# A change to a kernel

A Trainium2 kernel in raw Bass. Each change is traced through the code before it is run; then its result is given, and at the end why.

## The inputs

From the reference program:

~~~python
kernel_name = 'mk_prb_d1_jaxref_r8_58dbd1'
_drawn_inputs = setup_inputs
def setup_inputs(seed: int=0):
    np.random.seed(seed)
    _w = jnp.asarray
    def _L0_attn_setup():
        import jax, jax.numpy as jnp
        import numpy as np
        import math
        H = 16
        EPS = 1e-05
        key = jax.random.key(seed)
        ks = jax.random.split(key, 4)
        B, T, D = (2, 256, 128)
        s = 1.0 / math.sqrt(D)
        return {'x': jax.random.normal(ks[0], (B, T, D), dtype=jnp.float32), 'ln_g': jnp.ones((D,), jnp.float32), 'ln_b': jnp.zeros((D,), jnp.float32), 'Wq': jax.random.normal(ks[1], (D, D), jnp.float32) * s, 'bq': jnp.zeros((D,), jnp.float32), 'Wk': jax.random.normal(ks[2], (D, D), jnp.float32) * s, 'bk': jnp.zeros((D,), jnp.float32), 'Wv': jax.random.normal(ks[3], (D, D), jnp.float32) * s, 'bv': jnp.zeros((D,), jnp.float32)}
    _L0_attn_in = _L0_attn_setup()
    def _L0_ffn_setup():
        import jax, jax.numpy as jnp
        import numpy as np
        B, S, DIM = (2, 256, 128)
        HID = 256
        E, NSH, TOPK = (8, 2, 2)
        def _ffn(x, w1, w2, w3):
            return jax.nn.silu(x @ w1.T) * (x @ w3.T) @ w2.T
        key = jax.random.key(seed)
        ks = jax.random.split(key, 8)
        sc = 0.02
        return {'x': jax.random.normal(ks[0], (B, S, DIM), jnp.float32), 'router_w': jax.random.normal(ks[1], (E, DIM), jnp.float32) * sc, 'expert_bias': jnp.zeros((E,), jnp.float32), 'w1': jax.random.normal(ks[2], (E, HID, DIM), jnp.float32) * sc, 'w3': jax.random.normal(ks[3], (E, HID, DIM), jnp.float32) * sc, 'w2': jax.random.normal(ks[4], (E, DIM, HID), jnp.float32) * sc, 'sw1': jax.random.normal(ks[5], (NSH, HID, DIM), jnp.float32) * sc, 'sw3': jax.random.normal(ks[6], (NSH, HID, DIM), jnp.float32) * sc, 'sw2': jax.random.normal(ks[7], (NSH, DIM, HID), jnp.float32) * sc}
    _L0_ffn_in = _L0_ffn_setup()
    _d = {'L0_attn_x': _L0_attn_in['x'], 'L0_attn_ln_g': _L0_attn_in['ln_g'], 'L0_attn_ln_b': _L0_attn_in['ln_b'], 'L0_attn_Wq': _L0_attn_in['Wq'], 'L0_attn_bq': _L0_attn_in['bq'], 'L0_attn_Wk': _L0_attn_in['Wk'], 'L0_attn_bk': _L0_attn_in['bk'], 'L0_attn_Wv': _L0_attn_in['Wv'], 'L0_attn_bv': _L0_attn_in['bv'], 'L0_ffn_router_w': _L0_ffn_in['router_w'], 'L0_ffn_expert_bias': _L0_ffn_in['expert_bias'], 'L0_ffn_w1': _L0_ffn_in['w1'], 'L0_ffn_w3': _L0_ffn_in['w3'], 'L0_ffn_w2': _L0_ffn_in['w2'], 'L0_ffn_sw1': _L0_ffn_in['sw1'], 'L0_ffn_sw3': _L0_ffn_in['sw3'], 'L0_ffn_sw2': _L0_ffn_in['sw2']}
    _x0 = _d['L0_attn_x']
    _d['L0_attn_x'] = jax.random.normal(jax.random.fold_in(jax.random.key(seed), 1), (16, 512, 128), dtype=_x0.dtype)
    del _x0
    return _d
def setup_inputs(seed=0):
    import zlib
    import numpy as np
    out = dict(_drawn_inputs(seed))
    spreads = {'L0_attn_ln_g': (1.0, 0.6),
     'L0_attn_ln_b': (0.0, 0.391),
     'L0_attn_bq': (0.0, 2.0),
     'L0_attn_bk': (0.0, 2.0),
     'L0_attn_bv': (0.0, 0.401),
     'L0_ffn_expert_bias': (0.0, 0.8)}
    factors = {'L0_ffn_router_w': 8.0,
     'L0_ffn_w1': 8.0,
     'L0_ffn_w3': 8.0,
     'L0_ffn_w2': 8.0,
     'L0_ffn_sw1': 4.926,
     'L0_ffn_sw3': 4.899,
     'L0_ffn_sw2': 4.91}
    for name, (base, spread) in spreads.items():
        noise = np.random.default_rng([zlib.crc32(name.encode()), seed]).standard_normal(out[name].shape)
        drawn = base * np.exp(spread * noise) if base else spread * noise
        out[name] = jnp.asarray(drawn.astype(out[name].dtype))
    for name, factor in factors.items():
        out[name] = (out[name] * factor).astype(out[name].dtype)
    return out
~~~

## The kernel

This version passes the check below. Parts that the changes do not touch are left out, as marked.

~~~python
from contextlib import ExitStack
import concourse.bass as bass
from concourse import mybir
F32 = mybir.dt.float32
F32R = mybir.dt.float32r
U32 = mybir.dt.uint32
ALU = mybir.AluOpType
ACT = mybir.ActivationFunctionType
AX_X = mybir.AxisListType.X
P = 128
EPS = 1e-5
TERMS = 4
# ... lines 13 to 19 left out
TOP_K = 2
BANKS = 3
FAR_BELOW = -3.0e38
def prenorm_attention_moe(nc, x, vecs, wqkv, experts, router, router_bias, rank, tile_no, tri, ident_in, out):
# ... lines 24 to 27 left out
    NB = T // P
    TB = B * NB
    HC = HID // P
    HEADS = 16
    DH = D // HEADS
    GROUPS = HEADS // GROUP
    SCALE = float(DH) ** -0.5
    ROWS = DH * TERMS
    G_ALL = B * GROUPS
    TILES = (TOP_K * B * T + E * (T - 1)) // T
    SPARE = TILES - TOP_K * B
    REGION = B * T + T
    SLOTS = E * REGION + SPARE * T
    assert D == P and ROWS * GROUP == P and T == 512 and B % 2 == 0 and GROUPS == 4 and NB == 4
    assert tile_no.shape[0] >= TILES >= B
    def scratch(name, shape):
        return nc.dram_tensor(name, shape, F32, kind="Internal").ap()
    slots_dram = scratch("slots_dram", [SLOTS, D])
    routed_dram = scratch("routed_dram", [TILES * T, D])
    base_dram = scratch("base_dram", [B, P, NB, D])
    with ExitStack() as outer:
        def keep(name, shape, dt):
            return outer.enter_context(nc.sbuf_tensor(name, shape, dt))
        ident = keep("ident", [P, P], F32)
        xn = keep("xn", [P, TB, D], F32)
        r2 = keep("r2", [P, TB], F32)
        picks = [keep(f"pick{k}", [P, TB], F32) for k in range(TOP_K)]
        slots = [keep(f"slot{k}", [P, TB], U32) for k in range(TOP_K)]
        tile_expert = keep("tile_expert", [P, TILES], U32)
        tile_slot = keep("tile_slot", [P, TILES], U32)
        logits = keep("logits", [P, TB, E], F32)
        rank8 = keep("rank8", [P, E], F32)
        numbers = keep("numbers", [P, TILES], F32)
        before = keep("before", [P, P], F32)
        ones = keep("ones", [P, P], F32)
        zeros = keep("zeros", [P, NB, D], F32)
        shared_w = keep("shared_w", [P, 1, 2, NE - E, 3 * HID], F32R)
        env = locals()
        with nc.sbuf_tensor("xnT", [P, B, T], F32) as xnT:
            route_block(nc, {**env, "xnT": xnT})
            shared_block(nc, {**env, "xnT": xnT})
        routed_block(nc, env)
        attention_block(nc, env)
def attention_block(nc, env):
    vecs, wqkv, out = (env[k] for k in ("vecs", "wqkv", "out"))
    B, T, D, NB, NE, HID, DH, HEADS, GROUPS, ROWS, G_ALL, SCALE = (
        env[k] for k in ("B", "T", "D", "NB", "NE", "HID", "DH", "HEADS", "GROUPS", "ROWS", "G_ALL", "SCALE"))
    routed_dram, base_dram, ident, xn_all, r2_all, picks, slots = (
        env[k] for k in ("routed_dram", "base_dram", "ident", "xn", "r2", "picks", "slots"))
    LAST_PREP = B - 2
    with ExitStack() as ctx:
        def sb(name, shape, dt):
            return ctx.enter_context(nc.sbuf_tensor(name, shape, dt))
        def sem(name):
            return ctx.enter_context(nc.semaphore(name))
        vec = sb("vec", [P, 5], F32)
        bq_scaled = sb("bq_scaled", [P, 1], F32)
        wp_raw = sb("wp_raw", [P, 3, D], F32)
        wp_hi = sb("wp_hi", [P, 3, D], F32R)
        wp_lo = sb("wp_lo", [P, 3, D], F32R)
        xn = sb("xn_tile", [P, 2, NB, D], F32)
        xa = sb("xa", [P, NB, D], F32)
        r2 = sb("r2_tile", [P, NB], F32)
        slot = sb("slot_tile", [P, TOP_K, NB], U32)
        pick = sb("pick_tile", [P, TOP_K, NB], F32)
        routed = sb("routed", [P, TOP_K, NB, D], F32)
        base = sb("base", [P, 2, NB, D], F32)
        total = sb("total", [P, 2, NB, D], F32)
        xaT = sb("xaT", [P, T], F32)
        xaT_hi = sb("xaT_hi", [P, T], F32R)
        xaT_lo = sb("xaT_lo", [P, T], F32R)
        qT = sb("qT", [P, T], F32)
        kT = sb("kT", [P, T], F32)
        vT = sb("vT", [P, T], F32)
        q_terms = sb("q_terms", [P, 2, TERMS, T], F32R)
        k_terms = sb("k_terms", [P, 2, TERMS, T], F32R)
        q_stack = sb("q_stack", [P, GROUPS, GROUP, T], F32R)
        k_stack = sb("k_stack", [P, GROUPS, T], F32R)
        v_one = sb("v_one", [P, 2, NB, HEADS, DH + 1], F32)
        maxima = sb("maxima", [P, 2, GROUP * NB], F32)
        shift = sb("shift", [GROUP * NB, 2, P], F32R)
# ... lines 109 to 115 stand in the diff
        ps_out = ctx.enter_context(nc.psum_tensor("ps_out", [P, T], F32))
        ps_misc = ctx.enter_context(nc.psum_tensor("ps_misc", [P, T], F32))
        params_loaded = sem("params_loaded")
        consts_ready = sem("consts_ready")
        pool_consts = sem("pool_consts")
        dve_cleared = sem("dve_cleared")
        xn_loaded = [sem("xn_loaded0"), sem("xn_loaded1")]
        r2_taken = sem("r2_taken")
        xa_ready = sem("xa_ready")
        picked = sem("picked")
        gathered = [sem("gathered0"), sem("gathered1")]
        base_loaded = [sem("base_loaded0"), sem("base_loaded1")]
        total_step = sem("total_step")
        total_stored = [sem("total_stored0"), sem("total_stored1")]
        misc_filled = sem("misc_filled")
        misc_emptied = sem("misc_emptied")
        xa_hi_ready = sem("xa_hi_ready")
        xa_lo_ready = sem("xa_lo_ready")
        hi_terms = sem("hi_terms")
        lo_terms = sem("lo_terms")
        stacks_loaded = [sem(f"stacks_loaded{g}") for g in range(GROUPS)]
        scores_ready = sem("scores_ready")
        maxima_ready = sem("maxima_ready")
        shift_loaded = sem("shift_loaded")
        scoresT_ready = sem("scoresT_ready")
        probs_ready = sem("probs_ready")
        pv_done = sem("pv_done")
        oT_ready = sem("oT_ready")
        recip_ready = sem("recip_ready")
        PARAM_DMAS = 2
        TOTAL = TOP_K + 3
        USES = 2 * GROUPS + 5
        block = ctx.enter_context(nc.Block())
        LEAD_USES = 10
        LEAD_M = 5
        PREP_BEFORE = (0, 1, 2, 4)
        def misc_before(b, g):
            if not isinstance(b, int):
                return b * USES + (LEAD_USES + 2 * g - 1 + PREP_BEFORE[g])
            G = b * GROUPS + g
            prep = 5 * min(b, LAST_PREP)
            if b < LAST_PREP:
                prep += PREP_BEFORE[g]
            elif b == LAST_PREP:
                prep += 1 if g else 0
            else:
                prep += 1
            return LEAD_USES + max(G - 1, 0) + min(G, G_ALL - 1) + prep
        def use_m(b, g):
            return misc_before(b, g)
        def use_t(b, g):
            last = isinstance(b, int) and b == B - 1 and g == GROUPS - 1
            return misc_before(b, g) + (0 if last else 1)
        def use_prep(b, g, n):
            first = isinstance(b, int) and b == 0 and g == 0
            return misc_before(b, g) + (1 if first else 2) + n
        def use_of(kind, n):
            lead = {"xa": 0, "q": 1, "k": 2, "v": 3, "vt": 4}[kind]
            if isinstance(n, int) and n == 0:
                return lead
            if kind == "vt":
                return use_prep(n - 1, 0, 0)
            if isinstance(n, int) and n == 1:
                return LEAD_M + 1 + lead
            g, k = {"xa": (1, 0), "q": (2, 0), "k": (2, 1), "v": (3, 0)}[kind]
            return use_prep(n - 2, g, k)
        def bank(g, par, k):
            ring = 2 * GROUPS * GROUP * NB
            at = (par * GROUPS + g) * GROUP * NB + k
            if at >= BANKS:
                return at % BANKS, BANKS
            last = max(v for v in range(ring) if v % BANKS == at)
            return at, at + ring - last
        def batches(eng, body):
            body(0, 0)
            body(1, 1)
            with eng.Fori(1, B // 2 - 1) as pair:
                body(pair * 2, 0)
                body(pair * 2 + 1, 1)
            body(B - 2, 0)
# ... lines 196 to 202 left out
        def has_next(b):
            return not isinstance(b, int) or b < B - 1
        def half(b, par):
            return b // 2 if isinstance(b, int) else (b - par) // 2
        @block.sync
        def _(sp):
            def load_xn(n, par):
                if not (isinstance(n, int) and n < 3):
                    sp.wait_ge(xa_ready, n - 1)
                src = xn_all[:, bass.ds(n * NB, NB), :]
                sp.dma_start(xn[:, par], src).then_inc(xn_loaded[par], 16)
            sp.dma_start(vec[:, :], vecs).then_inc(params_loaded, 16)
            sp.dma_start(wp_raw[:, :, :], wqkv).then_inc(params_loaded, 16)
            def load_base(n, par):
                if not (isinstance(n, int) and n < 2):
                    sp.wait_ge(total_step, (n - 1) * TOTAL)
                src = base_dram[n] if isinstance(n, int) else base_dram[bass.ds(n, 1)].rearrange("o p n d -> (o p) n d")
                sp.dma_start(base[:, par], src).then_inc(base_loaded[par], 16)
            def store_total(n, par):
                sp.wait_ge(total_step, n * TOTAL + TOTAL)
                dst = out[n] if isinstance(n, int) else out[bass.ds(n, 1)].rearrange("o t d -> (o t) d")
                sp.dma_start(dst.rearrange("(n p) d -> p n d", p=P), total[:, par]).then_inc(total_stored[par], 16)
            def load_stacks(n, par, g, freed):
                sp.wait_ge(lo_terms, n * 2 + 2)
                if freed is not None:
                    sp.wait_ge(scoresT_ready, freed)
                rows = GROUP * DH
                sp.dma_start(k_stack[:, g, :].bitcast(F32),
                             k_terms[g * rows:(g + 1) * rows, par].bitcast(F32)).then_inc(stacks_loaded[g], 16)
                for j in range(GROUP):
                    h = g * GROUP + j
                    sp.dma_start(q_stack[j * ROWS:(j + 1) * ROWS, g, j, :].bitcast(F32),
                                 q_terms[h * DH:(h + 1) * DH, par].bitcast(F32)).then_inc(stacks_loaded[g], 16)
            def load_shift(g, par, emptied):
                sp.wait_ge(misc_emptied, emptied)
                for j in range(GROUP):
                    row = j * ROWS + SHIFT_SLOT
                    sp.dma_start(q_stack[row:row + 1, g, j, :].bitcast(F32),
                                 shift[j * NB:(j + 1) * NB, par, :].bitcast(F32)).then_inc(shift_loaded, 16)
            load_xn(1, 1)
            load_base(0, 0)
            sp.wait_ge(pool_consts, 1)
            for g in range(GROUPS):
                if g < 2:
                    sp.wait_ge(dve_cleared, g + 1)
                else:
                    sp.wait_ge(pool_consts, g)
                load_stacks(0, 0, g, None)
            load_shift(0, 0, LEAD_M + 1)
            def body(b, par):
                for g in range(GROUPS):
                    G = b * GROUPS + g
                    if g == 0 and prepares(b):
                        load_xn(b + 2, par)
                    if not at_end(b, g):
                        load_shift((g + 1) % GROUPS, (g + 1) % 2, use_m(b, g) + 1)
                    if g == 1 and has_next(b):
                        load_base(b + 1, 1 - par)
                    if g == 2 and not (isinstance(b, int) and b == 0):
                        store_total(b - 1, 1 - par)
                    if has_next(b):
                        load_stacks(b + 1, 1 - par, g, (G + 1) * (GROUP * NB))
            batches(sp, body)
            store_total(B - 1, (B - 1) % 2)
            for stored in total_stored:
                sp.wait_ge(stored, 8 * B)
        @block.gpsimd
        def _(pool):
            def wide(v):
                return v.rearrange("p (n o) -> p n o", o=1).broadcast_to([P, NB, D])
            def take_r2(n):
                pool.tensor_copy(r2[:, :], r2_all[:, bass.ds(n * NB, NB)]).then_inc(r2_taken, 1)
            def scale_xn(n, par):
                pool.wait_ge(r2_taken, n)
                pool.wait_ge(misc_filled, use_of("xa", n - 1) + 1)
                pool.wait_ge(xn_loaded[par], (half(n, par) + par) * 16)
                pool.tensor_tensor(xa[:, :, :], xn[:, par], wide(r2[:, :]), ALU.mult).then_inc(xa_ready, 1)
            def take_picks(n):
                for k in range(TOP_K):
                    pool.tensor_copy(slot[:, k, :], slots[k][:, bass.ds(n * NB, NB)]).then_inc(picked, 1)
# ... lines 283 to 291 stand in the diff
            def add_up(n, par):
                step = n * TOTAL
                for k in range(TOP_K):
                    pool.wait_ge(gathered[k], n * (16 * NB) + 16 * NB)
                    pool.tensor_tensor(routed[:, k], routed[:, k], wide(pick[:, k, :]), ALU.mult).then_inc(total_step, 1)
                pool.wait_ge(base_loaded[par], (half(n, par) + 1) * 16)
                if not (isinstance(n, int) and n < 2):
                    pool.wait_ge(total_stored[par], half(n, par) * 16)
                pool.wait_ge(total_step, step + TOP_K)
                pool.tensor_tensor(total[:, par], routed[:, 0], routed[:, 1], ALU.add).then_inc(total_step, 1)
                pool.wait_ge(total_step, step + (TOP_K + 1))
                pool.tensor_tensor(total[:, par], total[:, par], base[:, par], ALU.add).then_inc(total_step, 1)
                last = misc_before(B - 1, GROUPS - 1) + 2 if isinstance(n, int) and n == B - 1 else use_t(n + 1, 0) + 1
                pool.wait_ge(misc_emptied, last)
                pool.wait_ge(total_step, step + (TOP_K + 2))
                pool.tensor_tensor(total[:, par], total[:, par], attn[:, par], ALU.add).then_inc(total_step, 1)
            def split_xa(n):
                pool.wait_ge(xa_hi_ready, n + 1)
                if not (isinstance(n, int) and n == 0):
                    pool.wait_ge(misc_filled, use_of("v", n - 1) + 1)
                pool.tensor_tensor(xaT_lo[:, :], xaT[:, :], xaT_hi[:, :].bitcast(F32),
                                   ALU.subtract).then_inc(xa_lo_ready, 1)
            def split_qk(n, par):
                pool.wait_ge(hi_terms, n * 2 + 1)
                pool.tensor_tensor(q_terms[:, par, LO_SLOT_Q, :], qT[:, :],
                                   q_terms[:, par, HI_SLOTS_Q[0], :].bitcast(F32), ALU.subtract).then_inc(lo_terms, 1)
                pool.wait_ge(hi_terms, n * 2 + 2)
                pool.tensor_tensor(k_terms[:, par, LO_SLOT_K, :], kT[:, :],
                                   k_terms[:, par, HI_SLOTS_K[0], :].bitcast(F32), ALU.subtract).then_inc(lo_terms, 1)
            pool.tensor_tensor(xa[:, :, :], xn_all[:, 0:NB, :], wide(r2_all[:, 0:NB]), ALU.mult).then_inc(xa_ready, 1)
            pool.memset(fence[:, :], 0.0)
            pool.memset(q_terms[:, :, SHIFT_SLOT, :].bitcast(F32), 0.0)
            pool.memset(k_terms[:, :, SHIFT_SLOT, :].bitcast(F32), 1.0).then_inc(pool_consts, 1)
            for n in range(2):
                if n:
                    take_r2(n)
                    scale_xn(n, n)
                pool.memset(q_stack[:, n + 2].bitcast(F32), 0.0).then_inc(pool_consts, 1)
                split_xa(n)
                if n == 0:
                    pool.wait_ge(pool_consts, 1)
                split_qk(n, n)
            def body(b, par):
                if not (isinstance(b, int) and b == 0):
                    take_picks(b - 1)
                if prepares(b):
                    take_r2(b + 2)
                if not (isinstance(b, int) and b == 0):
                    gather(b - 1)
                if prepares(b):
                    scale_xn(b + 2, par)
                if not (isinstance(b, int) and b == 0):
                    add_up(b - 1, 1 - par)
                if prepares(b):
                    split_xa(b + 2)
                    split_qk(b + 2, par)
            batches(pool, body)
            take_picks(B - 1)
            gather(B - 1)
            add_up(B - 1, (B - 1) % 2)
        @block.tensor
        def _(pe):
            def begin(use):
                if not (isinstance(use, int) and use == 0):
                    pe.wait_ge(misc_emptied, use)
            def turn_blocks(use, src):
                begin(use)
                for t in range(NB):
                    last = pe.transpose(ps_misc[:, t * P:(t + 1) * P], src[:, t, :], ident[:, :])
                last.then_inc(misc_filled, 1)
            def prep(kind, n):
                use = use_of(kind, n)
                if kind == "xa":
                    pe.wait_ge(xa_ready, n + 1)
                    turn_blocks(use, xa)
                elif kind == "vt":
                    pe.wait_ge(misc_emptied, use_of("v", n) + 1)
                    turn_blocks(use, vT[:, :].rearrange("p (n q) -> p n q", q=P))
                else:
                    w = "qkv".index(kind)
# ... lines 372 to 421 left out
            def body(b, par):
                for g in range(GROUPS):
# ... lines 424 to 429 left out
                    for m in range(NB):
# ... lines 431 to 436 left out
                        elif not at_start(b, g):
# ... lines 438 to 452 left out
        def _(act):
            act.wait_ge(params_loaded, 16 * PARAM_DMAS)
            def empty(kind, n):
# ... lines 456 to 462 left out
                elif kind == "q":
# ... lines 464 to 466 left out
                elif kind == "k":
# ... lines 468 to 509 left out
        def _(dve):
# ... lines 511 to 515 left out
            dve.tensor_scalar(bq_scaled[:, :], vec[:, 2:3], SCALE, None, ALU.mult)
# ... lines 517 to 536 left out
            def make_shift(use, par):
                dve.wait_ge(misc_filled, use + 1)
                dve.tensor_scalar(shift[:, par, :], ps_misc[0:GROUP * NB, 0:P], -1.0, None,
                                  ALU.mult).then_inc(misc_emptied, 1)
            def finish_output(use, G, g, par, b_before=None):
# ... lines 542 to 551 left out
                dve.tensor_tensor(dst, o[:, :, :, 0:DH], rb, ALU.mult).then_inc(misc_emptied, 1)
# ... lines 553 to 588 left out
def route_block(nc, env):
    x, router, router_bias, rank, tile_no, tri, ident_in = (
        env[k] for k in ("x", "router", "router_bias", "rank", "tile_no", "tri", "ident_in"))
    B, T, D, NB, TB, E, TILES = (env[k] for k in ("B", "T", "D", "NB", "TB", "E", "TILES"))
    slots_dram, ident, xn, r2, logits_all, rank8, numbers, before, ones, zeros, SPARE, SLOTS = (
        env[k] for k in ("slots_dram", "ident", "xn", "r2", "logits", "rank8", "numbers", "before", "ones", "zeros",
                         "SPARE", "SLOTS"))
# ... lines 596 to 600 left out
    with ExitStack() as ctx:
        def sb(name, shape, dt=F32):
            return ctx.enter_context(nc.sbuf_tensor(name, shape, dt))
# ... lines 604 to 723 left out
        def _(dve):
# ... lines 725 to 743 left out
            def coefficients(c):
# ... lines 745 to 747 left out
                dve.scalar_tensor_tensor(out=bias, in0=mean, scalar=-1.0, in1=r,
                                         op0=ALU.mult, op1=ALU.mult).then_inc(coef_step, 1)
                dve.wait_ge(coef_step, done + 3)
                dve.tensor_tensor(vr, var, r, ALU.mult).then_inc(coef_step, 1)
                dve.wait_ge(coef_step, done + 4)
                dve.tensor_tensor(vrr, vr, r, ALU.mult).then_inc(coef_step, 1)
                dve.wait_ge(coef_step, done + 5)
                dve.tensor_scalar(ve2, vrr, EPS, None, ALU.add).then_inc(coef_step, 1)
            def normalise(n):
                dve.wait_ge(coef_step, n // CHUNK * COEF + 3)
                for t in range(n * NB, n * NB + NB // 2):
                    dve.tensor_scalar(xn[:, t, :], xn[:, t, :], coef[:, 1, t:t + 1], coef[:, 2, t:t + 1],
                                      ALU.mult, ALU.add).then_inc(normed[0], 1)
# ... lines 761 to 791 left out
def shared_block(nc, env):
    B, T, D, NB, TB, E, TILES, REGION = (env[k] for k in ("B", "T", "D", "NB", "TB", "E", "TILES", "REGION"))
# ... lines 794 to 808 left out
    with ExitStack() as ctx:
        def sb(name, shape, dt=F32):
            return ctx.enter_context(nc.sbuf_tensor(name, shape, dt))
# ... lines 812 to 820 left out
        slots = [sb(f"slot_in{k}", [P, TB], U32) for k in range(TOP_K)]
        moved = [sb(f"moved{k}", [P, TB]) for k in range(TOP_K)]
# ... lines 823 to 842 left out
        def begin_vector(dve):
            dve.tensor_scalar(region[:, :], rank8[:, :], float(-REGION), float(E * REGION),
                              ALU.mult, ALU.add).then_inc(region_ready, 1)
        def pick(dve, c, part):
# ... lines 847 to 851 left out
            if part == 0:
# ... lines 853 to 858 left out
                dve.tensor_tensor(y1, q1, rank, ALU.mult).then_inc(step, 1)
            elif part == 1:
# ... lines 861 to 865 left out
                dve.scalar_tensor_tensor(out=rs, in0=s1, scalar=FAR_BELOW, in1=lg,
                                         op0=ALU.mult, op1=ALU.add).then_inc(step, 1)
            elif part == 2:
# ... lines 869 to 873 left out
                dve.tensor_tensor(y2, q2, rank, ALU.mult).then_inc(step, 1)
            elif part == 3:
# ... lines 876 to 881 left out
            elif part == 4:
                dve.wait_ge(step, at + BOTH)
                for e in range(E):
                    start = upto[:, c * CB - 1, e:e + 1] if c else 0.0
                    dve.tensor_tensor_scan(up[:, :, e], ones[:, 0:CB], bo[:, :, e], start,
                                           ALU.mult, ALU.add).then_inc(step, 1)
                dve.wait_ge(step, at + (BOTH + E))
                dve.tensor_tensor(ea, up, bo, ALU.subtract).then_inc(step, 1)
            elif part == 7:
# ... lines 891 to 895 left out
                dve.tensor_tensor(o1, pl, s1, ALU.mult).then_inc(step, 1)
                dve.tensor_tensor(o2, pl, s2, ALU.mult).then_inc(step, 1)
# ... lines 898 to 903 left out
        def table(dve, part):
            at = TABLE
            if part == 0:
                dve.wait_ge(placed, CHUNKS + 1)
                dve.tensor_scalar(count[:, :], totals, 1.0 / T, None, ALU.mult).then_inc(step, 1)
# ... lines 909 to 916 left out
            elif part == 1:
                dve.wait_ge(step, at + 4)
                dve.tensor_tensor_scan(tiles_upto[:, :], ones[:, 0:E], tiles[:, :], 0.0,
                                       ALU.mult, ALU.add).then_inc(step, 1)
                dve.tensor_scalar(slots_over[:, :], tiles[:, :], float(-T), float(REGION),
                                  ALU.mult, ALU.add).then_inc(step, 1)
# ... lines 923 to 925 left out
            elif part == 2:
                dve.wait_ge(step, at + 7)
                dve.tensor_reduce(expert_no[:, :], past[:, :, :], AX_X, ALU.add).then_inc(step, 1)
                dve.tensor_tensor(past_slots[:, :, :], past[:, :, :], by_expert(slots_over[:, :], TILES),
                                  ALU.mult).then_inc(step, 1)
                dve.wait_ge(step, at + 9)
                dve.tensor_reduce(shift_of[:, :], past_slots[:, :, :], AX_X, ALU.add).then_inc(step, 1)
            elif part == 3:
                dve.wait_ge(step, at + 10)
                dve.tensor_scalar(tile_expert[:, :], expert_no[:, :], float(E - 1), None, ALU.min).then_inc(step, 1)
                dve.scalar_tensor_tensor(out=tile_slot[:, :], in0=numbers[:, :], scalar=float(T), in1=shift_of[:, :],
                                         op0=ALU.mult, op1=ALU.add).then_inc(step, 1)
                dve.tensor_tensor(diff[:, :], m2[:, :], m1[:, :], ALU.subtract).then_inc(step, 1)
        def rows_of_outputs(dve, part):
            at = TABLE + 13
            if part == 0:
                dve.wait_ge(step, at)
                dve.scalar_tensor_tensor(out=moved_by[:, :], in0=tiles_upto[:, :], scalar=float(T), in1=slots_over[:, :],
                                         op0=ALU.mult, op1=ALU.add).then_inc(step, 1)
                dve.wait_ge(step, at + 1)
                dve.tensor_tensor(moved_by[:, :], moved_by[:, :], region[:, :], ALU.subtract).then_inc(step, 1)
            elif part == 1:
                dve.wait_ge(step, at + 2)
                dve.tensor_tensor(slot1[:, :, :], sel1[:, :, :], by_expert(moved_by[:, :], TB), ALU.mult).then_inc(step, 1)
                dve.tensor_tensor(slot2[:, :, :], sel2[:, :, :], by_expert(moved_by[:, :], TB), ALU.mult).then_inc(step, 1)
            elif part == 2:
# ... lines 952 to 954 left out
            elif part == 3:
# ... lines 956 to 959 left out
        def while_vector(dve, n, u):
# ... lines 961 to 974 left out
            elif 4 <= part < 8:
# ... lines 976 to 1002 left out
        def scatter(pool, scattered):
            for c in range(CHUNKS):
                pool.wait_ge(step, (c + 1) * STEPS)
                for t in range(c * CB, (c + 1) * CB):
                    for k in range(TOP_K):
# ... lines 1008 to 1011 left out
            pool.wait_ge(scattered, 16 * TOP_K * TB)
# ... lines 1013 to 1015 left out
        def end_vector(dve):
# ... lines 1017 to 1021 left out
            dve.tensor_tensor(picks[1][:, :], e_diff[:, :], picks[0][:, :], ALU.mult).then_inc(weight_step, 1)
# ... lines 1023 to 1042 left out
def feed_forward(nc, env, name, rounds, per_round, tokens, result, residual=None, meanwhile=None, by_tile=False,
                 lead=None, turned=False):
    T, D, NB, E, HID, HC = (env[k] for k in ("T", "D", "NB", "E", "HID", "HC"))
# ... lines 1046 to 1054 left out
    with ExitStack() as ctx:
        def sb(label, shape, dt):
            return ctx.enter_context(nc.sbuf_tensor(f"{name}_{label}", shape, dt))
# ... lines 1058 to 1273 left out
        def _(dve):
# ... lines 1275 to 1278 left out
            def multiply(n, q, u):
# ... lines 1280 to 1285 left out
                dve.tensor_tensor(prod[:, r, :], ps_h3[:, u % 2, :], gate[:, r, :], ALU.mult).then_inc(prod_ready, 1)
# ... lines 1287 to 1356 left out
~~~

## The check

Each version is built for the chip and then run in the instruction-level simulator with its race detector on. The run must end, and the outputs must be finite and agree with the reference within bounds. A version can fail by a data race, a semaphore race, a deadlock, NaN or inf, wrong values, a read of memory that it has not written, or a refusal by the build. The simulator fills memory that was never written with NaN and refuses most reads of bytes that still belong to an earlier tile. The race detector takes semaphore waits and drains, with what follows from them, as order. Queue order serves between TensorE's matmuls and transposes, except in the row-tile case below; on another engine it does not order a compute instruction's write after an earlier compute instruction's read, whatever the distance. It also counts as data races, when nothing orders them, two engines on one PSUM bank and 32-partition quadrant, reads included; two matmuls from different row tiles of one tiling mode into one bank and quadrant; and two Pool instructions in which different Q7 cores both read or both write the same 16 partitions, the cores being counted from each operand's start partition. A wait on an engine's compute instruction covers its earlier compute instructions. Most reads of SBUF or PSUM bytes last written under another tensor's name are refused, padding included.

## Change 1, to the kernel above

~~~diff
--- before.py
+++ after.py
@@ -109,7 +109,7 @@
         probs = sb("probs", [P, PROBS_RING, GROUP, T], F32)
         oT = sb("oT", [P, T], F32)
         recip = sb("recip", [P, NB, GROUP], F32)
-        fence = sb("fence", [P, 1], F32)
+        fence = sb("fence", [P, TOP_K * NB], F32)
         attn = sb("attn", [P, 2, NB, D], F32)
         ps_scores = ctx.enter_context(nc.psum_tensor("ps_scores", [P, BANKS, T], F32))
         ps_scoresT = ctx.enter_context(nc.psum_tensor("ps_scoresT", [P, BANKS, T], F32))
@@ -283,9 +283,14 @@
                     pool.tensor_copy(pick[:, k, :], picks[k][:, bass.ds(n * NB, NB)]).then_inc(picked, 1)
             def gather(n):
                 pool.wait_ge(picked, n * (2 * TOP_K) + 2 * TOP_K)
-                pool.tensor_tensor(fence[:, :], fence[:, :], fence[:, :], ALU.mult)
                 for k in range(TOP_K):
                     for t in range(NB):
+                        if t:
+                            pool.wait_ge(gathered[k], n * (16 * NB) + 16 * t)
+                        elif k:
+                            pool.wait_ge(gathered[k - 1], n * (16 * NB) + 16 * NB)
+                        mark = fence[:, k * NB + t:k * NB + t + 1]
+                        pool.tensor_tensor(mark, mark, mark, ALU.mult)
                         pool.indirect_dma_start(routed[:, k, t, :], None, routed_dram,
                                                 bass.IndirectOffsetOnAxis(ap=slot[:, k, t:t + 1], axis=0)
                                                 ).then_inc(gathered[k], 16)
~~~

### Trace

1. The diff, in order.
 - Hunk 1: `fence` in SBUF grows from `[P, 1]` to `[P, TOP_K * NB]`, which is `[128, 8]` F32, 4 to 32 bytes per partition.
 - Hunk 2: `gather` loses its single whole-`fence` multiply. Each of its 8 indirect DMAs into `routed[:, k, t, :]` now has a one-column multiply on `mark` in front, and all but the first also a wait on `gathered[k]` or `gathered[k - 1]`. The DMA and its `.then_inc(gathered[k], 16)` are unchanged.

2. Space. `ROWS * GROUP == P` with ROWS = 8*4 = 32 gives GROUP = 4. T = 512, B = 16, TB = 64, TILES = 39. With 8 routed and 2 shared experts, the outer tensors take about 52,468 bytes per partition, with `xn` 32,768 and `shared_w` 12,288. The attention tensors without `probs` take about 121,132 bytes before the change, so about 173,600 together. `probs` takes 8,192 per ring slot, and `PROBS_RING` is left out. Four slots give 206,368 against about 212,800; five would not fit, and the passing version fits. The slack is at least about 6,400 bytes, against 28 of growth.

3. Who writes the new columns? `pool.memset(fence[:, :], 0.0)` uses the full slice, so all 8 columns hold 0 under the name `fence`. Does a wait stand between it and the first `mark`? The first gather is `gather(0)` in body(1, 1), after `take_picks(0)`. `pool.wait_ge(picked, n * (2 * TOP_K) + 2 * TOP_K)` is 4 for n = 0, met by the four Pool copies that follow the memset. A wait on an engine's compute instruction covers its earlier compute instructions, so the memset is complete.

4. Columns within one gather: `mark` is column k*4 + t, namely 0,1,2,3 for k = 0 and 4..7 for k = 1. No two multiplies share bytes, so missing waits between them cannot matter. All operands start at partition 0, so each Q7 core keeps its own 16 partitions. The op is in place on F32 SBUF, `[P, 1]` for both inputs and output, legal for Pool; 0*0 stays 0.

5. Columns across batches: column 7 of batch n is rewritten in batch n+1. Between them `add_up(n)` waits `total_step` at step+2, step+3 and step+4 on later Pool instructions, and the next gather waits on `picked`. Those waits cover every multiply of batch n. The reuse is ordered.

6. Semaphore values, n = 0: DMA (0,0) has no gathered wait. Then `gathered[0]` is awaited at 16, 32, 48 before t = 1, 2, 3. For k = 1, t = 0 the wait is `gathered[0]` ≥ 64; then `gathered[1]` ≥ 16, 32, 48. For n = 7 the base is 448: 464, 480, 496, then 512 on `gathered[0]`, and the same three on `gathered[1]`. For n = 15 the base is 960, ending at 1008 and 1024. Each equals the increments of the DMAs already issued on that semaphore.

7. Could different increments meet such a wait? The Trainium skill's DMA page warns that two in-flight DMAs sharing one semaphore can pass an intermediate threshold early. Here DMA t is issued only after DMA t-1 reached its full 16, so one is in flight per semaphore. Entering batch n, `add_up(n - 1)` has waited both semaphores at 64n. No mixed increments exist, so this closes.

8. Deadlock: does any awaited DMA need something Pool does later? Each awaited DMA is already issued, reads `routed_dram` from an earlier block and `slot`, and waits on no other engine. `take_r2` precedes the gather and `scale_xn` follows; both are merely delayed. At the tail, `gather(B - 1)` is followed by `add_up(B - 1)` in the old order.

9. Did the removed multiply carry an order? It had no increment. Old uses of `routed` that the DMA overwrites are the scaling multiplies and `total = routed0 + routed1`; they bring `total_step` to step+3, and `pool.wait_ge(total_step, step + (TOP_K + 1))` completes them before the next gather. `slot` is overwritten by `take_picks(n + 1)` only after `add_up(n)` waited both gathered totals. `slot` is read after the `picked` wait.

10. The new waits inside `Fori` use n = pair*2 - 1 or pair*2, in the form `n * (16 * NB) + 16 * t`, the same affine kind as the threshold in `add_up`. How the builder assigns registers to them is not printed, leaving a small residue.

11. Forecast: no fault found. The riskiest new access is the first read of columns 1 to 7 of `fence`, closed by the full-width memset and the `picked` wait. The new intermediate `gathered` waits are safe because the DMAs are now serial. The version should pass, slower in the gather.

Verdict before the run: it passes the check (chance of passing: 95 in 100).

### Result

The version passed the check. It also gave the right result on a Trainium2 chip.

## Why change 1 passed

A near version failed with a data race:

~~~text
RaceCondition: Single-core race (core 0)
READ(fence) without proper synchronization with prior op WRITE(fence) which is Pool instruction #209, but this READ is only synchronized with Pool instructions through #207.
Prior Instruction I-6460 :  PL TensorTensor wait:S[picked]>=4 out=[dt.float32@fence_set:[[1, 128], [1, 1]]] in=[dt.float32@fence_set:[[1, 128], [1, 1]], dt.float32@fence_set:[[1, 128], [1, 1]]] op=AluOpType.mult 
Current Instruction I-6465 :  PL TensorTensor wait:S[gathered0]>=16 out=[dt.float32@fence_set:[[1, 128], [1, 1]]] in=[dt.float32@fence_set:[[1, 128], [1, 1]], dt.float32@fence_set:[[1, 128], [1, 1]]] op=AluOpType.mult 
~~~

From that version to this one:

~~~diff
--- before.py
+++ after.py
@@ -110,5 +110,5 @@
         oT = sb("oT", [P, T], F32)
         recip = sb("recip", [P, NB, GROUP], F32)
-        fence = sb("fence", [P, 1], F32)
+        fence = sb("fence", [P, TOP_K * NB], F32)
         attn = sb("attn", [P, 2, NB, D], F32)
         ps_scores = ctx.enter_context(nc.psum_tensor("ps_scores", [P, BANKS, T], F32))
@@ -290,5 +290,6 @@
                         elif k:
                             pool.wait_ge(gathered[k - 1], n * (16 * NB) + 16 * NB)
-                        pool.tensor_tensor(fence[:, :], fence[:, :], fence[:, :], ALU.mult)
+                        mark = fence[:, k * NB + t:k * NB + t + 1]
+                        pool.tensor_tensor(mark, mark, mark, ALU.mult)
                         pool.indirect_dma_start(routed[:, k, t, :], None, routed_dram,
                                                 bass.IndirectOffsetOnAxis(ap=slot[:, k, t:t + 1], axis=0)
~~~

The riskiest point is eight multiplies per `gather` with nothing that orders one after another. `mark = fence[:, k * NB + t:k * NB + t + 1]` keeps it right: k * 4 + t gives columns 0 to 7 once each, so within a batch no multiply reads or writes another's bytes.

The near version multiplied all of a one-column `fence` each time. Its message names I-6460 (`S[picked]>=4`, the multiply for k = 0, t = 0) and I-6465 (`S[gathered0]>=16`, the one for t = 1). The second was synchronized only through Pool #207, while the write was #209. The multiply has no increment, and `gathered[0]` is raised by the indirect DMA, so in the checker's account that wait did not cover the multiply. The rule, from the message: a wait on a DMA's semaphore does not complete a Pool instruction issued before that DMA when no wait or drain on Pool had covered it before the DMA was issued.

Across batches a column is reused only after `add_up(n)` has waited on `total_step`, raised by later Pool instructions. First reads are covered by `pool.memset(fence[:, :], 0.0)` and the wait on `picked`. The kernel before the change had one multiply per `gather`, with those same waits between batches.

The trace in hindsight. The forecast was right. Step 4 decided it, with step 5 for reuse in the next batch and step 3 for the first read. The recount agrees: 52,468 and 121,132 bytes outside `probs`, TILES = 39, waits at 464, 480, 496 and 512 for n = 7, and 1008 and 1024 for n = 15. Step 2 rested on the unprinted `PROBS_RING`, and step 10 left open how the builder handles thresholds inside `Fori`; the result settles both, since the version built, ran and passed. Step 4 said missing waits between the multiplies cannot matter with separate columns, and the near version's race shows they do matter with one shared column. The slower gather forecast in step 11 is not settled, since no timing is shown.

To carry over. When an unsignalled Pool instruction on a scratch tile is repeated before each indirect DMA, check that every repeat has its own bytes, or a wait on a later Pool compute instruction's increment or an explicit Pool drain between uses; a wait on the DMA's own semaphore was not counted as such here.
